# A change to a kernel

A Trainium2 kernel in raw Bass. Each change is traced through the code before it is run; then its result is given, and at the end why.

## The inputs

The reference program's inputs, by name, type and shape:

~~~text
L0_attn_a_x: float32 [2, 512, 256]
L0_attn_a_block_values: float32 [128, 64, 64, 16]
L0_attn_a_cols: int32 [128]
L0_attn_a_rows: int32 [128]
L0_attn_b_Wq: float32 [2048, 256]
L0_attn_b_Wk: float32 [512, 256]
L0_attn_b_Wv: float32 [512, 256]
L0_attn_b_Wo: float32 [256, 2048]
L0_attn_b_q_scale: float32 [128]
L0_attn_b_k_scale: float32 [128]
L0_ffn_gate_w: float32 [16, 256]
L0_ffn_w13: float32 [16, 352, 256]
L0_ffn_w2: float32 [16, 256, 176]
L0_ffn_sw13: float32 [704, 256]
L0_ffn_sw2: float32 [256, 352]
~~~

## The kernel

This version passes the check below. Parts that the changes do not touch are left out, as marked.

~~~python
from contextlib import ExitStack
import concourse.bass as bass
from concourse import mybir
F32 = mybir.dt.float32
F32R = mybir.dt.float32r
BF16 = mybir.dt.bfloat16
I32 = mybir.dt.int32
ALU = mybir.AluOpType
ACT = mybir.ActivationFunctionType
AX_X = mybir.AxisListType.X
P = 128
B, C, D = 2, 512, 256
NT = B * C // P
GC = C // P
KH = D // P
# ... lines 16 to 20 left out
OB, DB, RING = 8, 8, 6
NE, EI, TOPK = 16, 176, 6
# ... lines 23 to 27 left out
HALF = B * C // 2
HT = NT // 2
NH, NKV, HD = 16, 4, 128
REP = NH // NKV
NU = B * REP
NQ = C // P
POFF = [P * (j * (j + 1) // 2) for j in range(NQ + 1)]
TOFF = [P * sum(NQ - i for i in range(k)) for k in range(NQ + 1)]
FIRST_COLS = 2 * SHARED[0] + NE
FIRST_W2 = KH * FIRST_COLS
LN_EPS = 1e-5
QK_EPS = 1e-6
MASKED = -1e30
# ... lines 41 to 71 stand in the diff
    xt_hi, xt_lo = sb("xt_hi", [P, KH, B * C], F32R), sb("xt_lo", [P, KH, B * C], F32R)
    s = {n: cm(f"{tag}_{n}") for n in ("xt_ready", "xt_hi_done", "xt_lo_done")}
    def low_half(v, half):
        for kh in range(KH):
            b = half * KH + kh
            v.wait_ge(s["xt_hi_done"], b + 1)
            dst = slice(half * HALF, half * HALF + HALF)
            v.tensor_tensor(xt_lo[:, kh, dst], banks[b][:], xt_hi[:, kh, dst].bitcast(F32),
# ... lines 80 to 95 stand in the diff
        for b in range(halves[0] * KH, halves[-1] * KH + KH):
            half, kh = divmod(b, KH)
            a.wait_ge(s["xt_ready"], b + 1)
            a.activation(xt_hi[:, kh, half * HALF:half * HALF + HALF], banks[b][:], ACT.Copy)\
             .then_inc(s["xt_hi_done"], 1)
    return xt_hi, xt_lo, s["xt_hi_done"], s["xt_lo_done"], dict(first_half=first_half, low_half=low_half, tensor=tensor, scalar=scalar)
def first_ffn_weights(tag, cm, pm, prefetched):
    hi, lo, raw = pm["first_hi"][:], pm["first_lo"][:], pm["first_w"][:, 0:FIRST_W2]
    hi_done, lo_done = cm(f"{tag}_w13_hi_done"), cm(f"{tag}_w13_lo_done")
# ... lines 105 to 107 left out
    def low(g):
        g.wait_ge(hi_done, 1)
        g.tensor_tensor(lo, raw, hi.bitcast(F32), ALU.subtract).then_inc(lo_done, 1)
    return dict(round=round_high, low=low, hi=hi, lo=lo, hi_done=hi_done, lo_done=lo_done)
def conv_phase(nc, cm, pm, ps, ins, following, prefetch, first_weights):
    with ExitStack() as ctx:
# ... lines 114 to 116 left out
        DROW = ND * BS
# ... lines 118 to 120 left out
        xn = [shared[:, b * DB * DROW:b * DB * DROW + GC * D].rearrange("p (n t) -> p n t", n=GC) for b in range(B)]
# ... lines 122 to 146 left out
        stats, moments = sb("stats", [P, NT, 6], F32), sb("moments", [P, NT, 2], F32)
        var_eps, rstd = sb("var_eps", [P, NT], F32), sb("rstd", [P, NT], F32)
# ... lines 149 to 159 left out
        BANKS = 4
# ... lines 161 to 164 left out
        FIRST_BLOCKS = 14
# ... lines 166 to 181 left out
        def sync(sp):
# ... lines 183 to 186 left out
            def input_half(b):
                part = slice(b * GC, (b + 1) * GC)
                sp.dma_start(X[:, part, :].rearrange("p n t -> p (n t)"),
                             ins["x_tiles"][:, b * GC * D:(b + 1) * GC * D]).then_inc(x_in[b], 16)
            sp.dma_start(colrow[:, 0:1], ins["cols"].rearrange("(n a) -> n a", a=1)).then_inc(s["cr_in"], 16)
# ... lines 192 to 194 left out
            sp.dma_start(line[:, 0, :], ins["cols"].rearrange("(a n) -> a n", a=1)).then_inc(s["line_in"], 16)
# ... lines 196 to 204 left out
        def scalar(a):
            def round_input(i):
                if i == 0:
                    a.wait_ge(s["pads_ready"], 2)
                a.wait_ge(s["xn_ready"], GC * (i // 4 + 1))
                dst, src = copies(i)
                a.activation(dst(xc_hi), src, ACT.Copy).then_inc(s["xc_hi_done"], 1)
            def round_banks(st, banks=range(SB)):
# ... lines 213 to 215 left out
                for q in banks:
                    a.wait_ge(s["summed"], st * SB + q + 1)
                    sums, cols = ps[q % BANKS][:].rearrange("p (w o) -> p w o", o=OB), slice(q * OB, (q + 1) * OB)
                    a.activation(full[slot][:, :, cols], sums[:, NLOW:NW, :], ACT.Copy)
                    a.activation(ws_hi[slot][:, :, cols], sums[:, 0:NLOW, :], ACT.Copy).then_inc(s["ws_hi_done"], 1)
# ... lines 221 to 237 left out
            a.wait_ge(s["added"], 2 + 2 * NBLK)
# ... lines 239 to 243 left out
        def gpsimd(g):
            g.iota(pair_iota[:], pattern=[[NW // 2, 2], [NCB // 2, 2], [NCB, NCB // 2], [1, NCB // 2]], base=0,
                   channel_multiplier=0).then_inc(s["iota_done"], 1)
            g.memset(pm["minus_half"][:], -0.5).then_inc(s["const_done"], 1)
            g.memset(pm["ident"][:], 0.0).then_inc(s["const_done"], 1)
# ... lines 249 to 258 left out
            def clear_sums(parts):
                for q in parts:
# ... lines 261 to 263 left out
            for b in range(B):
                part = slice(b * GC, (b + 1) * GC)
                g.wait_ge(s["var_ready"], b + 1)
                g.tensor_tensor(rstd[:, part], var_eps[:, part], pm["minus_half"][:, part], ALU.pow)\
                 .then_inc(s["rstd_ready"], 1)
            g.wait_ge(s["xn_ready"], NT)
            clear_sums(range(3, ZEROED))
            g.wait_ge(s["rstd_ready"], B)
            for d in range(NDC):
                if d in (1, 2):
                    g.wait_ge(s["xc_lo_done"], 4 * d)
                if d >= 3:
                    g.wait_ge(s["added"], 2 + 2 * DB * (d - 2))
# ... lines 277 to 282 stand in the diff
            dst = X[:].rearrange("p (b g) t -> p g b t", b=B)[:, r]
            v.tensor_tensor(dst, dst, ps[4 + r][:].rearrange("p (b t) -> p b t", b=B), ALU.add)\
             .then_inc(s["x_added"], 1)
            v.wait_ge(s["x_added"], n + 1)
            following["statistics"](v, [following["order"].index(b * GC + r) for b in range(B)])
        def vector(v):
# ... lines 289 to 295 left out
            v.scalar_tensor_tensor(out=pair[:], in0=colrow_f[:, 0:1], scalar=float(NCB), in1=colrow_f[:, 1:2],
                                   op0=ALU.mult, op1=ALU.add).then_inc(s["pair_part"], 1)
# ... lines 298 to 320 left out
            def add_block(i, pairs):
# ... lines 322 to 324 left out
                for k in range(2):
# ... lines 326 to 328 left out
                    add = v.tensor_tensor(dst, dst, src, ALU.add)
                    add._wait_ge(s["added"], i * 2 + k + 1)
                    add.then_inc(s["added"], 1)
            def statistics(b):
                v.wait_ge(x_in[b], 16)
                for n in range(b * GC, (b + 1) * GC):
                    v.bn_stats(stats[:, n, :], X[:, n, :]).then_inc(s["stats_done"], 1)
            def variances(b):
                for n in range(b * GC, (b + 1) * GC):
                    v.wait_ge(s["stats_done"], n + 1)
                    v.bn_aggr(moments[:, n, :], stats[:, n, :]).then_inc(s["moments_done"], 1)
                v.wait_ge(s["moments_done"], (b + 1) * GC)
                part = slice(b * GC, (b + 1) * GC)
                v.tensor_scalar(var_eps[:, part], moments[:, part, 1], LN_EPS, None, ALU.add)                 .then_inc(s["var_ready"], 1)
            def normalize(b):
                v.wait_ge(s["rstd_ready"], b + 1)
                for n in range(b * GC, (b + 1) * GC):
                    v.tensor_scalar(xn[b][:, n - b * GC, :], X[:, n, :], moments[:, n, 0:1], rstd[:, n:n + 1],
                                    ALU.subtract, ALU.mult).then_inc(s["xn_ready"], 1)
# ... lines 348 to 358 left out
            v.scalar_tensor_tensor(out=line_sum[:], in0=line_f[:, 0, :], scalar=float(NCB // 2), in1=line_f[:, 1, :],
                                   op0=ALU.mult, op1=ALU.add).then_inc(s["cr_conv"], 1)
# ... lines 361 to 365 left out
            v.tensor_tensor(line_sum[:], line_sum[:], line_high[:, 0, :], ALU.add).then_inc(s["cr_conv"], 1)
            normalize(0)
            v.wait_ge(s["cr_conv"], 7)
            v.tensor_tensor(line_pair[:], line_sum[:], line_high[:, 1, :], ALU.add).then_inc(s["cr_conv"], 1)
# ... lines 370 to 381 left out
            v.sem_inc(s["added"], 2)
            v.wait_ge(s["cr_conv"], 8)
            pairs = load_pairs(0)
# ... lines 385 to 389 left out
            for i in range(2, FIRST_BLOCKS):
                add_block(i, pairs if i < DB else more)
            done, pairs = FIRST_BLOCKS, more
            for st in range(2, NPE):
                for q in range(SB):
                    low_banks(st, range(q, q + 1))
                    end = done + BANK_BLOCKS[st - 2][q]
                    edge = -(-done // DB) * DB
                    more = load_pairs(edge // DB) if edge < end else pairs
                    for i in range(done, end):
                        add_block(i, pairs if i < edge else more)
                    done, pairs = end, more
            for r in range(GC // 2):
                for st in range(NPE, NST):
                    low_sums(st, r)
            for n in range(2):
                add_rows(v, n)
# ... lines 407 to 412 stand in the diff
                for n in steps:
                    t.matmul(ps[4 + n % GC][:], zeros[:, 0:P], zeros[:], start=n < GC, stop=False)
# ... lines 415 to 429 left out
            def products(st, c, r, half=None):
                w, tap = pair_index(c, 2 * r), st * 2
                batch = slice(0, B) if half is None else slice(half, half + 1)
                bank = ps[4 + r][:, batch.start * D:batch.stop * D]
                hi, lo = (x[:, c, batch, bass.ds(tap, D)] for x in (xc_hi, xc_lo))
                w_hi, w_lo = (x[slot_of(st)][:, w:w + 2, :].rearrange("p c o -> p (c o)") for x in (ws_hi, ws_lo))
                for lhs, rhs in ((w_hi, hi), (w_lo, hi), (w_hi, lo)):
                    t.matmul(bank, lhs, rhs, start=False, stop=False)
# ... lines 438 to 467 left out
            def convolve_added():
                for st in range(NPE, NST):
                    convolve_piece(st, 0)
                    with t.If(flag != 0):
                        t.wait_ge(s["added"], 2 + 2 * NBLK)
# ... lines 473 to 493 left out
            for q in range(SB):
# ... lines 495 to 498 left out
                if q >= SB // 2:
                    for c, r in LOW_PAIRS[2 * q - SB:2 * q - SB + 2]:
                        products(0, c, r, 0)
            t.wait_ge(s["xc_lo_done"], 4 * B)
            for c, r in LOW_PAIRS:
                products(0, c, r, 1)
            finish_products(0)
            for st in range(2, NPE):
                sum_and_convolve(st, LAST_PACE if st == NPE - 1 else PACE)
            convolve_last_banks()
            convolve_added()
    def ended(e):
        e.wait_ge(s["conv_done"], GC)
    return (lambda v: add_rows(v, 3)), ended, (sync, scalar, gpsimd, vector, tensor)
def attention_weights(cm, pm):
    nq, nkv = KH * REP * HD, KH * 2 * HD
    q_hi, q_lo = (pm["held"][:, i * nq:(i + 1) * nq].rearrange("p (k f) -> p k f", k=KH) for i in range(2))
    kv_hi, kv_lo = (pm["held"][:, 2 * nq + i * nkv:2 * nq + (i + 1) * nkv].rearrange("p (k f) -> p k f", k=KH)
                    for i in range(2))
    s = {n: cm(f"qkv_{n}") for n in ("w_in", "wq_hi_done", "wq_lo_done", "wkv_hi_done", "wkv_lo_done")}
    def views(raw):
        both = raw[:].rearrange("p (k f) -> p k f", k=KH)
        return both[:, :, 0:REP * HD], both[:, :, REP * HD:(REP + 2) * HD]
# ... lines 522 to 528 left out
    def low_q(p, raw, g):
        p.wait_ge(s["wq_hi_done"], g + 1)
        p.tensor_tensor(q_lo, views(raw)[0], q_hi.bitcast(F32), ALU.subtract).then_inc(s["wq_lo_done"], 1)
    return dict(parts=(q_hi, q_lo, kv_hi, kv_lo), s=s, round_kv=round_kv, round_q=round_q, low_kv=low_kv, low_q=low_q)
def ffn_phase(nc, cm, pm, ps, ins, tag, factors, turn_banks, unfinished, prefetched, following, qkv, first_weights, ended, closing, out):
    with ExitStack() as ctx:
        sb = lambda n, s, d: ctx.enter_context(nc.sbuf_tensor(f"{tag}_{n}", s, d))
        xt_hi, xt_lo, xt_hi_done, xt_done, ln = layernorm_engines(tag, factors, [ps[i] for i in turn_banks], 2,
                                                               ctx, nc, cm, pm, ps)
        WC = KH * 2 * P
        wraw = [sb(f"wraw{i}", [P, WC + D], F32) for i in range(2)]
        w_hi = [sb(f"w_hi{i}", [P, WC + D], F32R) for i in range(2)]
        w_lo = [sb(f"w_lo{i}", [P, WC + D], F32R) for i in range(2)]
        act = [sb(f"act{i}", [P, HALF], F32) for i in range(2)]
# ... lines 543 to 548 left out
        gate_rows = sb("gate_rows", [P, B * C], F32)
        table = pm["spare"]
        qkv_raw = sb("qkv_raw", [P, KH * (REP + 2) * HD], F32) if qkv is not None else None
# ... lines 552 to 570 left out
        pg, pu, py = ps[0:4:2], ps[1:4:2], ps[4:8]
        order = factors["order"]
        closed = closing[0] + closing[1]
        A, LAST = NTILE - 2, NTILE - 1
# ... lines 575 to 577 left out
        def sync(sp):
# ... lines 579 to 598 left out
            if out is not None:
                for n, q in enumerate(closed):
                    sp.wait_ge(s["x_added"], n + 1)
# ... lines 602 to 605 left out
        def gate_up_weights(m, slot, rows, gu, k):
            out_rows = rows
            if isinstance(m, int) and m == 0:
                first = k * FIRST_COLS + gu * (rows + NE)
                out_rows = rows + NE if gu == 0 else rows
            else:
                first = (k * 2 + gu) * rows
# ... lines 613 to 623 left out
        def scalar(a):
# ... lines 625 to 636 left out
            def silu(n, half, rows, reuse, part=None):
                cols, _ = columns(part)
# ... lines 639 to 641 left out
                a.activation(act[half][0:rows, cols], pg[half][0:rows, cols], ACT.Silu).then_inc(s["act_done"], 1)
            def round_h(n, half, slot, rows, reuse, part=None):
                cols, k = columns(part)
# ... lines 645 to 647 left out
                a.activation(h_hi[slot][0:rows, cols], h_f[half][0:rows, cols], ACT.Copy).then_inc(s["h_hi_done"], 1)
# ... lines 649 to 652 left out
            def round_last():
                a.wait_ge(s["last_w_in"], 32)
                for cols in (slice(0, WC), slice(WC, WC + D)):
                    a.activation(last_hi[:, cols], last_raw[:, cols], ACT.Copy).then_inc(s["last_hi_done"], 1)
            def tile(m, par, u0, next_use, rows, next_rows, opened=False):
                if not opened:
                    silu(2 * m, 0, rows, not isinstance(m, int) or m >= 1)
                if not opened:
                    round_w13(m + 1, 1 - par, next_use, next_rows, not isinstance(m, int) or m >= 1)
                if isinstance(m, int) and m == NSH - 1:
                    round_last()
                round_h(2 * m, 0, u0, rows, not isinstance(m, int) or m >= 2)
                round_w2(m, par, rows, not isinstance(m, int) or m >= 2)
                if isinstance(m, int) and m == 0:
                    copy_logits(1)
                silu(2 * m + 1, 1, rows, not isinstance(m, int) or m >= 1)
                if isinstance(m, int) and m == NSH - 1:
                    a.wait_ge(s["gate_t"], TOKEN_WEIGHTS + 1)
                    a.activation(gate_rows[:, 0:HALF], pg[0][:], ACT.Copy).then_inc(s["gate_rows_ready"], 1)
# ... lines 672 to 680 stand in the diff
                if m == 1:
                    a.wait_ge(s["gate_v"], SHIFTED)
                    a.activation(lexp[:], lsh[:], ACT.Exp).then_inc(s["gate_a"], 1)
# ... lines 684 to 693 left out
            if qkv is not None:
# ... lines 695 to 707 left out
        def gpsimd(g):
# ... lines 709 to 724 left out
            def scale_set(n, half, st, part=None):
                cols, k = columns(part)
                gates = in_set(gate_rows[:], st)
                g.wait_ge(s["act_done"], n + 1 + k)
                if part is None:
                    dst, src = (x[half][:].rearrange("p (a c) -> p a c", a=2) for x in (scaled, act))
                else:
                    dst, src, gates = scaled[half][:, cols], act[half][:, cols], gates[:, part]
                g.tensor_tensor(dst, src, gates, ALU.mult).then_inc(s["scaled_done"], 1)
            def low_last():
                for k, cols in enumerate((slice(0, WC), slice(WC, WC + D))):
                    g.wait_ge(s["last_hi_done"], k + 1)
                    g.tensor_tensor(last_lo[:, cols], last_raw[:, cols], last_hi[:, cols].bitcast(F32), ALU.subtract)\
                     .then_inc(s["last_lo_done"], 1)
            def tile(m, par, routed, rows, next_rows):
                if routed:
                    scale(2 * m, 0)
                low_w13(m + 1, 1 - par, next_rows)
                low_w2(m, par, rows)
# ... lines 744 to 750 stand in the diff
            low_last()
            g.wait_ge(s["gate_rows_ready"], 2)
            with g.Fori(0, NRT // 2 - 1) as i:
# ... lines 754 to 759 left out
            if following is not None:
                qkv["low_q"](g, qkv_raw, 0)
            scale_set(n + 2, 0, 1)
            if following is not None:
# ... lines 764 to 766 left out
            if following is not None:
                following["powers"](g, 0)
        def tiles_of(n):
            return range(order[2 * closed[n]], order[2 * closed[n]] + 2)
        def add_tokens(v, n):
            q = closed[n]
            v.wait_ge(s["y_ready"], n + 1)
            dst = X[:, order[2 * q]:order[2 * q] + 2, :].rearrange("p t d -> p (t d)")
            v.tensor_tensor(dst, dst, py[q][:], ALU.add).then_inc(s["x_added"], 1)
        def last_tokens(v):
            for n in (2, 3):
                add_tokens(v, n)
            for n in (2, 3):
                v.wait_ge(s["x_added"], n + 1)
                following["statistics"](v, tiles_of(n))
        def vector(v):
            ln["first_half"](v, unfinished)
            ln["low_half"](v, 1)
            step = s["gate_v"]
            def spread(x, n=NE):
                return x[:].unsqueeze(2).to_broadcast([P, NT, n])
            def gate_shift():
                v.wait_ge(s["gate_t"], LOGITS + 1)
# ... lines 790 to 793 left out
            def gate_softmax():
                v.wait_ge(s["gate_a"], EXPONENTS)
                v.tensor_reduce(lsum[:], lexp[:], AX_X, ALU.add).then_inc(step, 1)
# ... lines 797 to 813 left out
            def gate_weights():
                v.wait_ge(step, 7 + 2 * NT)
                v.tensor_reduce(ssum[:], sel[:], AX_X, ALU.add).then_inc(step, 1)
                v.wait_ge(step, 8 + 2 * NT)
                v.tensor_scalar(ssum[:], ssum[:], 1e-20, None, ALU.add).then_inc(step, 1)
# ... lines 819 to 825 left out
            def hidden(n, half, rows, routed, part=None):
                cols, k = columns(part)
# ... lines 828 to 838 left out
            def low_hidden(n, half, slot, rows, part=None):
                cols, k = columns(part)
                v.wait_ge(s["h_hi_done"], n + 1 + k)
                v.wait_ge(s["h_ready"], n + 1 + k)
                v.tensor_tensor(h_lo[slot][0:rows, cols], h_f[half][0:rows, cols],
                                h_hi[slot][0:rows, cols].bitcast(F32), ALU.subtract).then_inc(s["h_lo_done"], 1)
# ... lines 845 to 871 left out
            if following is not None:
                for q in range(2):
                    v.wait_ge(s["x_added"], q + 1)
# ... lines 875 to 885 left out
        def tensor(t):
# ... lines 887 to 892 left out
            def gate_weights():
                t.wait_ge(s["comb_ready"], 1)
                t.wait_ge(s["h_ready"], 2 * NSH - 1)
                for half, bank in enumerate((pg[0], pu[0])):
                    for j in range(4):
                        mm = t.transpose(bank[:, j * P:(j + 1) * P],
                                         comb[:, 4 * half + j, :, :].rearrange("p r e -> p (r e)"), pm["ident"][:])
                    mm.then_inc(s["gate_t"], 1)
            def gate_up(n, half, m, slot, rows, reuse):
# ... lines 902 to 905 left out
                if isinstance(n, int) and n == 2:
                    t.wait_ge(s["gate_a"], LOGITS_COPIED + 1)
                tok = slice(half * HALF, (half + 1) * HALF)
                products = []
                for gu in range(2):
                    out_rows = gate_up_weights(m, slot, rows, gu, 0)[0]
                    vhi, vlo = ([gate_up_weights(m, slot, rows, gu, k)[1][part] for k in range(KH)] for part in range(2))
                    steps = [(w[k], xt_hi[:, k, tok]) for k in range(KH) for w in (vhi, vlo)]
                    steps += [(vhi[k], xt_lo[:, k, tok]) for k in range(KH)]
                    products += [(gu, q, out_rows, w, x) for q, (w, x) in enumerate(steps)]
                new_half = isinstance(n, int) and n < 2
# ... lines 917 to 922 stand in the diff
                        if q < 2 * KH and q % 2 == 0:
                            t.wait_ge(xt_hi_done, KH * n + q // 2 + 1)
                        elif q >= 2 * KH:
                            t.wait_ge(xt_done, KH * n + q - 2 * KH + 1)
                    mm = t.matmul((pg, pu)[gu][half][0:out_rows, :], w, x, start=q == 0, stop=q == 3 * KH - 1)
                mm.then_inc(s["gu_ready"], 1)
            def down(n, half, m, slot, hslot, rows, first):
# ... lines 930 to 933 left out
                for j in range(4):
                    tok = slice(j * P, (j + 1) * P)
                    bank = py[2 * half + j // 2][:, (j % 2) * D:(j % 2 + 1) * D]
                    trio = ((h_hi, vhi), (h_lo, vhi), (h_hi, vlo))
                    for q, (h, w) in enumerate(trio):
                        mm = t.matmul(bank, h[hslot][0:rows, tok], w, start=first and q == 0 and j % 2 == 0,
                                      stop=False, skip_group_check=True)
                mm.then_inc(s["down_done"], 1)
            def gate_up_set(n, half, weights, st):
                t.wait_ge(s["h_ready"], n - 1)
                whi, wlo = weights
                for gu in range(2):
                    vhi, vlo = ([x[:, (k * 2 + gu) * P:(k * 2 + gu + 1) * P] for k in range(KH)] for x in (whi, wlo))
                    steps = [(w[k], in_set(xt_hi[:, k, :], st)) for k in range(KH) for w in (vhi, vlo)]
                    steps += [(vhi[k], in_set(xt_lo[:, k, :], st)) for k in range(KH)]
                    for q, (w, x) in enumerate(steps):
                        mm = t.matmul((pg, pu)[gu][half][:], w, x, start=q == 0, stop=q == 3 * KH - 1)
                mm.then_inc(s["gu_ready"], 1)
            def down_set(hslot, weights, pairs, last):
                whi, wlo = (x[:, WC:WC + D] for x in weights)
                for p, q in pairs:
                    for j in range(2):
                        tok = slice((2 * p + j) * P, (2 * p + j + 1) * P)
                        for k, (h, w) in enumerate(((h_hi, whi), (h_lo, whi), (h_hi, wlo))):
                            mm = t.matmul(py[q][:, j * D:(j + 1) * D], h[hslot][:, tok], w, start=False,
                                          stop=last and k == 2, skip_group_check=True)
                    if last:
                        mm.then_inc(s["y_ready"], 1)
# ... lines 962 to 969 stand in the diff
                    gate_weights()
                if n >= 2:
# ... lines 972 to 979 left out
            before, at, last = ((w_hi[(A - 1) % 2], w_lo[(A - 1) % 2]), (w_hi[A % 2], w_lo[A % 2]), (last_hi, last_lo))
# ... lines 981 to 983 left out
            gate_up_set(n, 0, at, 0)
# ... lines 985 to 991 left out
            gate_up_set(n + 2, 0, at, 1)
            t.wait_ge(s["w2_lo_done"], A + 1)
            t.wait_ge(s["h_lo_done"], n + 1)
            down_set(2, at, list(enumerate(closing[0])), False)
            t.wait_ge(s["h_lo_done"], n + 2)
            down_set(3, last, list(enumerate(closing[0])), True)
# ... lines 998 to 1001 left out
            down_set(4, at, list(enumerate(closing[1])), False)
            for part in range(2):
                t.wait_ge(s["h_lo_done"], n + 4 + part)
                down_set(5, last, [(part, closing[1][part])], True)
    def ended_ffn(e):
        e.wait_ge(s["y_ready"], 4)
    return last_tokens, ended_ffn, (sync, scalar, gpsimd, vector, tensor)
def attention_phase(nc, cm, pm, ps, ins, factors, unfinished, qkv, following, prefetch, first_weights, ended):
    with ExitStack() as ctx:
        sb = lambda n, s, d: ctx.enter_context(nc.sbuf_tensor(f"at_{n}", s, d))
        xt_hi, xt_lo, xt_hi_done, xt_done, ln = layernorm_engines("at", factors, [ps[i] for i in (4, 6, 5, 7)], 3, ctx, nc, cm, pm,
                                                               ps)
        GW = (REP + 2) * HD
        wraw = sb("wraw", [P, KH * GW], F32)
        wq_hi, wq_lo, wkv_hi, wkv_lo = qkv["parts"]
        oraw = sb("oraw", [P, REP * D], F32)
# ... lines 1018 to 1021 left out
        ksq = sb("ksq", [P, NT, HD], F32)
        kn = sb("kn", [P, NT, HD], F32)
        kt_hi, kt_lo = sb("kt_hi", [P, B, C], F32R), sb("kt_lo", [P, B, C], F32R)
        v_hi, v_lo = sb("v_hi", [P, NT, HD], F32R), sb("v_lo", [P, NT, HD], F32R)
        qt_hi, qt_lo = sb("qt_hi", [P, 2, C], F32R), sb("qt_lo", [P, 2, C], F32R)
        qsq = sb("qsq", [P, 2, C], F32)
# ... lines 1028 to 1040 left out
        S_BANK = ((0, 0), (0, P), (1, 0), (2, 0))
        QSUM_COL = 3 * P
        Q_BANK, T_BANK, O_BANK = 3, 4, 7
# ... lines 1044 to 1058 left out
        def sync(sp):
# ... lines 1060 to 1064 left out
            with sp.Fori(1, NKV) as g:
                sp.wait_ge(s["wq_lo_done"], g)
# ... lines 1067 to 1069 left out
        def scalar(a):
# ... lines 1071 to 1073 left out
            def square_keys(g, banks):
                for q in banks:
                    a.wait_ge(s["kv_ready"], g * 4 + (q + 1))
# ... lines 1077 to 1081 left out
            def round_values(g, banks=range(4)):
                for q in banks:
                    kv = kv_bank(g, q)[:].rearrange("p (t f) -> p t f", t=2)
                    a.activation(v_hi[:, 2 * q:2 * q + 2, :], kv[:, :, HD:2 * HD], ACT.Copy).then_inc(s["v_hi_done"], 1)
            def query(g, u):
                a.wait_ge(s["q_ready"], g * NU + (u + 1))
                a.activation(qsq[:, u % 2, :], ps[Q_BANK][:], ACT.Square).then_inc(s["qsq_done"], 1)
                a.activation(qt_hi[:, u % 2, :], ps[Q_BANK][:], ACT.Copy).then_inc(s["qt_hi_done"], 1)
# ... lines 1090 to 1099 left out
            def group_steps(g, ks, last):
                for k in ks:
                    score, turn, value, ahead = steps_of(k)
                    if score is not None:
                        sl = score % 2
                        for j in reversed(range(NQ)):
# ... lines 1106 to 1109 left out
                            bank, col = S_BANK[j]
# ... lines 1111 to 1128 left out
                    if k == 1:
                        a.wait_ge(s["o_in"], g * 16 + 16)
                        a.wait_ge(s["acc_free"], g * 4 + 4)
# ... lines 1132 to 1162 left out
        def gpsimd(p):
# ... lines 1164 to 1167 left out
                    p.tensor_tensor(krs[:, part], ksum_eps[:, part], pm["minus_half"][:, part], ALU.pow)\
# ... lines 1169 to 1171 left out
                p.tensor_tensor(qrs[:, u % 2, :], qsum[:, u % 2, :], pm["minus_half"][:, 0:NQ], ALU.pow)\
# ... lines 1173 to 1175 left out
            def low_output_weights(g, part):
                p.wait_ge(s["wo_hi_done"], g + 1)
                heads = slice(part * REP // 2, (part + 1) * REP // 2)
                cols = slice(heads.start * D, heads.stop * D)
# ... lines 1180 to 1195 left out
            factors["powers"](p, 1)
            key_factors(0, (0,))
            query_factor(0, 0)
            key_factors(0, (1,))
            with p.Fori(0, NKV - 1) as g:
                group(g, False)
# ... lines 1202 to 1207 stand in the diff
            v.tensor_tensor(dst, dst, ps[Y_BANKS[last][q]][:], ALU.add).then_inc(s["acc_free"], 1)
        def last_output(v):
            add_output(v, NKV - 1, 3, True)
            v.wait_ge(s["acc_free"], 4 * NKV + 4)
            following["statistics"](v, range(NT - 2, NT))
        def vector(v):
            def key_sums(g, b):
                v.wait_ge(s["ksum_done"], g * NT + NQ * (b + 1))
                part = slice(b * NQ, (b + 1) * NQ)
                v.tensor_scalar(ksum_eps[:, part], ksum[:, part], 1.0 / HD, QK_EPS, ALU.mult, ALU.add)\
# ... lines 1218 to 1265 left out
            def maxima(g, u, tiles):
                sl = u % 2
                for j in tiles:
                    bank, col = S_BANK[j]
# ... lines 1270 to 1286 left out
            def group_steps(g, ks, pending):
                for k in ks:
                    score, turn, value, ahead = steps_of(k)
                    first = opening(g) and k == 0
# ... lines 1291 to 1329 left out
            def group(g, last):
# ... lines 1331 to 1343 left out
                if last:
                    v.wait_ge(s["acc_free"], g * 4 + 6)
                    following["statistics"](v, range(HT))
                    following["variances"](v, 0)
                add_output(v, g, 2, last)
                if not last:
                    query_sum(g + 1, 0)
                    group_steps(g + 1, (0, 1), True)
# ... lines 1352 to 1358 stand in the diff
            v.sem_inc(s["acc_free"], 4)
            key_sums(0, 0)
            ln["low_half"](v, 1)
            normal_keys(0, 0)
# ... lines 1363 to 1368 left out
            with v.Fori(0, NKV - 1) as g:
                v.wait_ge(s["acc_free"], g * 4 + 4)
                group(g, False)
            v.wait_ge(s["acc_free"], 4 * NKV)
            group(NKV - 1, True)
        def tensor(t):
            def triple(dst, lhs, rhs, start, stop, in_opened_bank=False):
                (lh, ll), (rh, rl) = lhs, rhs
                for q, (l, r) in enumerate(((lh, rh), (ll, rh), (lh, rl))):
# ... lines 1378 to 1380 left out
            def keys_and_values(g, banks):
                for q in banks:
                    for j in range(2):
                        tok = slice((2 * q + j) * P, (2 * q + j + 1) * P)
                        for k in range(KH):
                            m = triple(kv_bank(g, q)[:, j * 2 * HD:(j + 1) * 2 * HD],
# ... lines 1387 to 1407 stand in the diff
                    t.wait_ge(s["qt_lo_done"], g * NU + u)
                tok = slice(b * C, (b + 1) * C)
                col = slice(h * HD, (h + 1) * HD)
                for k in range(KH):
                    m = triple(ps[Q_BANK][:], (wq_hi[:, k, col], wq_lo[:, k, col]),
                               (xt_hi[:, k, tok], xt_lo[:, k, tok]), k == 0, k == KH - 1)
                m.then_inc(s["q_ready"], 1)
# ... lines 1415 to 1430 left out
            def open_group(g):
                for b in range(B):
                    turn_keys(g, b)
                t.wait_ge(s["wq_lo_done"], g + 1)
                query(g, 0)
            def group_steps(g, ks, last, pending=False):
                def scores(u):
# ... lines 1438 to 1440 left out
                    def diagonal(j):
                        bank, col = S_BANK[j]
# ... lines 1443 to 1447 left out
                    for j in reversed(range(NQ)):
                        bank, col = S_BANK[j]
# ... lines 1450 to 1485 left out
                for k in ks:
# ... lines 1487 to 1505 left out
                    if k == 1:
                        t.wait_ge(s["acc_free"], g * 4 + 3)
                        t.wait_ge(s["v_lo_done"], g * 4 + 4)
                    if k == 2:
                        t.wait_ge(s["acc_free"], g * 4 + 4)
# ... lines 1511 to 1529 left out
            def project(g, q, last=False, tiles=(0, 1)):
                b, j0 = divmod(2 * q, NQ)
                t.wait_ge(s["ot_lo_done"], g * NU + (REP * (b + 1)))
                for j in tiles:
                    tok = slice((j0 + j) * P, (j0 + j + 1) * P)
# ... lines 1535 to 1540 left out
            def group(g, last):
# ... lines 1542 to 1547 left out
                else:
# ... lines 1549 to 1551 left out
                    project(g, 2)
                    t.wait_ge(s["kt_lo_done"], g * B + 2 * B)
                    query_sum(g + 1, 0)
# ... lines 1555 to 1568 stand in the diff
            with t.Fori(0, NKV - 1) as g:
                group(g, False)
            group(NKV - 1, True)
    def ended_attention(e):
        e.wait_ge(s["y_ready"], 4 * NKV)
    return last_output, ended_attention, (sync, scalar, gpsimd, vector, tensor)
def build(nc, ins, out):
    with ExitStack() as ctx:
        cm = lambda n: ctx.enter_context(nc.semaphore(n))
        sb = lambda n, s, d: ctx.enter_context(nc.sbuf_tensor(n, s, d))
        ps = [ctx.enter_context(nc.psum_tensor(f"bank{i}", [P, 512], F32)) for i in range(8)]
        pm = {
            "X": sb("X", [P, NT, D], F32),
            "xn": sb("xn", [P, NT, D], F32),
            "ident": sb("ident", [P, P], F32),
# ... lines 1584 to 1588 left out
            "moments": sb("moments", [P, NT, 2], F32),
            "var_eps": sb("var_eps", [P, NT], F32),
            "rstd": sb("rstd", [P, NT], F32),
# ... lines 1592 to 1595 left out
            "minus_half": sb("minus_half", [P, B * NCB], F32),
            "held": sb("held", [P, 4 * KH * REP * HD], F32R),
        }
# ... lines 1599 to 1606 stand in the diff
            sp.dma_start(pm["first_w"][:, 0:FIRST_W2], ins["sw13_0"]).then_inc(first_in, 16)
            sp.dma_start(pm["first_w"][0:rows, FIRST_W2:FIRST_W2 + D], ins["sw2"][0:rows, :]).then_inc(first_in, 16)
        prefetch = [(first_ffn, lambda e: e.wait_ge(first_in, 32)),
                    (first_ffn, lambda e: e.wait_ge(first_in, 64))]
        first = [first_ffn_weights(tag, cm, pm, prefetch[i][1]) for i, tag in enumerate(("f1", "f2"))]
        rest, ended, conv = conv_phase(nc, cm, pm, ps, ins, factors[0], prefetch[0], first[0])
        rest, ended, ffn1 = ffn_phase(nc, cm, pm, ps, ins, "f1", factors[0], (6, 7, 4, 5), rest, prefetch[0],
                                      factors[1], qkv, first[0], ended, ((0, 2), (1, 3)), None)
        rest, ended, attention = attention_phase(nc, cm, pm, ps, ins, factors[1], rest, qkv, factors[2], prefetch[1],
                                                 first[1], ended)
        rest, ended, ffn2 = ffn_phase(nc, cm, pm, ps, ins, "f2", factors[2], (4, 5, 6, 7), rest, prefetch[1],
                                      None, None, first[1], ended, ((0, 1), (2, 3)), out)
        block = ctx.enter_context(nc.Block())
# ... lines 1620 to 1649 left out
def kernel(**inputs):
# ... lines 1651 to 1676 left out
    for m, rows in enumerate(SHARED):
        parts = [shared13[0, r0:r0 + rows], shared13[1, r0:r0 + rows]]
# ... lines 1679 to 1684 left out
    for name, value in layouts.items():
        value = np.ascontiguousarray(value)
        arrays[f"in_{name}"] = value
        ins[name] = nc.dram_tensor(f"in_{name}", value.shape, mybir.dt.from_np(value.dtype), kind="ExternalInput").ap()
# ... lines 1689 to 1691 left out
~~~

## The check

Each version is built for the chip and then run in the instruction-level simulator with its race detector on. The run must end, and the outputs must be finite and agree with the reference within bounds. A version can fail by a data race, a semaphore race, a deadlock, NaN or inf, wrong values, a read of memory that it has not written, or a refusal by the build. The simulator fills memory that was never written with NaN and refuses most reads of bytes that still belong to an earlier tile. The race detector takes semaphore waits and drains, with what follows from them, as order. Queue order serves between TensorE's matmuls and transposes, except in the row-tile case below; on another engine it does not order a compute instruction's write after an earlier compute instruction's read, whatever the distance. It also counts as data races, when nothing orders them, two engines on one PSUM bank and 32-partition quadrant, reads included; two matmuls from different row tiles of one tiling mode into one bank and quadrant; and two Pool instructions in which different Q7 cores both read or both write the same 16 partitions, the cores being counted from each operand's start partition. A wait on an engine's compute instruction covers its earlier compute instructions. Most reads of SBUF or PSUM bytes last written under another tensor's name are refused, padding included.

## Change 1, to the kernel above

~~~diff
--- before.py
+++ after.py
@@ -41,31 +41,36 @@
 def keep_busy(t, pm, bank, count):
     for _ in range(count):
         t.matmul(bank[:], pm["zeros"][:, 0:P], pm["zeros"][:], start=True, stop=True)
-def layernorm_factors(tag, cm, pm, order):
+def layernorm_factors(tag, cm, pm, order, parts):
     stats, moments, var_eps, rstd, X, xn = (pm[n] for n in ("stats", "moments", "var_eps", "rstd", "X", "xn"))
     s = {n: cm(f"{tag}_{n}") for n in ("stats_done", "moments_done", "var_ready", "rstd_ready", "xn_ready")}
     def statistics(v, positions):
         for n in positions:
             v.bn_stats(stats[:, n, :], X[:, order[n], :]).then_inc(s["stats_done"], 1)
-    def variances(v, half):
-        part = slice(half * HT, half * HT + HT)
-        v.wait_ge(s["stats_done"], half * HT + HT)
-        for n in range(half * HT, half * HT + HT):
+    def positions(part):
+        return range(NT)[parts[part]]
+    def through(part):
+        return sum(len(positions(i)) for i in range(part + 1))
+    def variances(v, part):
+        cols = parts[part]
+        v.wait_ge(s["stats_done"], through(part))
+        for n in positions(part):
             v.bn_aggr(moments[:, n, :], stats[:, n, :]).then_inc(s["moments_done"], 1)
-        v.wait_ge(s["moments_done"], half * HT + HT)
-        v.tensor_scalar(var_eps[:, part], moments[:, part, 1], LN_EPS, None, ALU.add).then_inc(s["var_ready"], 1)
-    def powers(g, half):
-        part = slice(half * HT, half * HT + HT)
-        g.wait_ge(s["var_ready"], half + 1)
-        g.tensor_tensor(rstd[:, part], var_eps[:, part], pm["minus_half"][:, part], ALU.pow)\
+        v.wait_ge(s["moments_done"], through(part))
+        v.tensor_scalar(var_eps[:, cols], moments[:, cols, 1], LN_EPS, None, ALU.add).then_inc(s["var_ready"], 1)
+    def powers(g, part):
+        cols = parts[part]
+        g.wait_ge(s["var_ready"], part + 1)
+        g.tensor_tensor(rstd[:, cols], var_eps[:, cols], pm["minus_half"][:, cols], ALU.pow)\
          .then_inc(s["rstd_ready"], 1)
-    def normalize(v, half):
-        v.wait_ge(s["rstd_ready"], half + 1)
-        for n in range(half * HT, half * HT + HT):
+    def normalize(v, part):
+        v.wait_ge(s["rstd_ready"], part + 1)
+        for n in positions(part):
             v.tensor_scalar(xn[:, n, :], X[:, order[n], :], moments[:, n, 0:1], rstd[:, n:n + 1],
                             ALU.subtract, ALU.mult).then_inc(s["xn_ready"], 1)
     return dict(statistics=statistics, variances=variances, powers=powers, normalize=normalize,
-                xn_ready=s["xn_ready"], order=order)
+                xn_ready=s["xn_ready"], order=order, last=len(parts) - 1,
+                ready_order=[n for part in range(len(parts)) for n in positions(part)])
 def layernorm_engines(tag, factors, banks, fillers, ctx, nc, cm, pm, ps):
     sb = lambda n, s, d: ctx.enter_context(nc.sbuf_tensor(f"{tag}_{n}", s, d))
     xn = pm["xn"]
@@ -80,16 +85,18 @@
                             ALU.subtract).then_inc(s["xt_lo_done"], 1)
     def first_half(v, unfinished):
         unfinished(v)
-        factors["variances"](v, 1)
+        factors["variances"](v, factors["last"])
         low_half(v, 0)
-        factors["normalize"](v, 1)
+        factors["normalize"](v, factors["last"])
     def tensor(t, half):
-        t.wait_ge(factors["xn_ready"], HT * half + HT)
-        for kh in range(KH):
-            b = half * KH + kh
-            for j in range(HT):
-                m = t.transpose(banks[b][:, j * P:(j + 1) * P], xn[:, HT * half + j, kh * P:(kh + 1) * P], pm["ident"][:])
-            m.then_inc(s["xt_ready"], 1)
+        for done in range(HT * half, HT * half + HT):
+            n = factors["ready_order"][done]
+            cols = slice((n - HT * half) * P, (n - HT * half + 1) * P)
+            t.wait_ge(factors["xn_ready"], done + 1)
+            for kh in range(KH):
+                m = t.transpose(banks[half * KH + kh][:, cols], xn[:, n, kh * P:(kh + 1) * P], pm["ident"][:])
+                if done == HT * half + HT - 1:
+                    m.then_inc(s["xt_ready"], 1)
         if half == 0:
             keep_busy(t, pm, ps[0], fillers)
     def scalar(a, halves=range(2)):
@@ -277,6 +284,7 @@
                 g.dma_start(raw_d[d % 3], ins["wtaps"][d].rearrange("p (n f) -> p n f", n=DB)).then_inc(raw_d_in[d % 3], 16)
             first_weights["low"](g)
             following["powers"](g, 0)
+            following["powers"](g, 1)
         def add_rows(v, n):
             r = LAST_ORDER[n]
             v.wait_ge(s["conv_done"], n + 1)
@@ -407,6 +415,8 @@
             following["variances"](v, 0)
             following["normalize"](v, 0)
             add_rows(v, 2)
+            following["variances"](v, 1)
+            following["normalize"](v, 1)
         def tensor(t):
             t.wait_ge(s["zeros_ready"], 1)
             def open_accumulators(steps):
@@ -672,9 +682,9 @@
                 round_h(2 * m + 1, 1, u0 + 1, rows, not isinstance(m, int) or m >= 2)
             rows_of = list(SHARED) + [P] * NRT
             ln["scalar"](a, (0,))
+            ln["scalar"](a, (1,))
             ended(a)
             round_w13(1, 1, 1, rows_of[1], False)
-            ln["scalar"](a, (1,))
             silu(0, 0, rows_of[0], False)
             copy_logits(0)
             for m in range(NSH):
@@ -744,7 +754,7 @@
                 if routed:
                     scale(2 * m + 1, 1)
             rows_of = list(SHARED) + [P] * NRT
-            factors["powers"](g, 1)
+            factors["powers"](g, factors["last"])
             g.wait_ge(factors["xn_ready"], NT)
             for m in range(NSH):
                 tile(m, m % 2, False, rows_of[m], rows_of[m + 1])
@@ -917,6 +927,8 @@
                 if new_half:
                     products.sort(key=lambda p: (p[1] >= 2 * KH, p[0], p[1]))
                 for gu, q, out_rows, w, x in products:
+                    if isinstance(n, int) and n == 0 and gu == 0 and q == 2 * KH:
+                        ln["tensor"](t, 1)
                     if isinstance(n, int) and n == 2 and gu == 1 and q == 0:
                         turn_logits()
                     if new_half and gu == 0:
@@ -962,8 +974,6 @@
             ln["tensor"](t, 0)
             for n in range(2 * NSH):
                 gate_up(n, n % 2, n // 2, (n // 2) % 2, SHARED[n // 2], n >= 2)
-                if n == 0:
-                    ln["tensor"](t, 1)
                 if n == 3:
                     t.wait_ge(s["gate_v"], SHIFTED)
                 if n == 2 * NSH - 1:
@@ -1202,6 +1212,7 @@
             group(NKV - 1, True)
             first_weights["low"](p)
             following["powers"](p, 0)
+            following["powers"](p, 1)
         def add_output(v, g, q, last=False):
             v.wait_ge(s["y_ready"], g * 4 + (q + 1))
             dst = X[:, 2 * q:2 * q + 2, :].rearrange("p t d -> p (t d)")
@@ -1352,7 +1363,9 @@
                 else:
                     v.wait_ge(s["acc_free"], g * 4 + 7)
                     following["statistics"](v, range(HT, NT - 2))
+                    following["variances"](v, 1)
                     following["normalize"](v, 0)
+                    following["normalize"](v, 1)
             ln["first_half"](v, unfinished)
             v.wait_ge(s["scale_in"], 32)
             v.tensor_tensor(kq_scale[:], scales[:, 0:1], scales[:, 1:2], ALU.mult).then_inc(s["scale_ready"], 1)
@@ -1387,21 +1400,36 @@
                                        (xt_hi[:, k, tok], xt_lo[:, k, tok]),
                                        (wkv_hi[:, k, :], wkv_lo[:, k, :]), k == 0, k == KH - 1)
                     m.then_inc(s["kv_ready"], 1)
-            def first_keys_and_values(banks, high_ready, low_ready):
-                def products(q, pairs, first, last):
-                    steps = [(j, k, x, w) for j in range(2) for k in range(KH) for x, w in pairs]
-                    for n, (j, k, x, w) in enumerate(steps):
+            def first_keys_and_values(banks, ready, between=None):
+                def products(q, k, pairs, first, last):
+                    steps = [(j, x, w) for j in range(2) for x, w in pairs]
+                    for n, (j, x, w) in enumerate(steps):
                         tok = slice((2 * q + j) * P, (2 * q + j + 1) * P)
                         m = t.matmul(kv_bank(0, q)[:, j * 2 * HD:(j + 1) * 2 * HD], x[:, k, tok], w[:, k, :],
                                      start=first and n == 0, stop=last and n == len(steps) - 1,
                                      skip_group_check=True)
                     return m
-                t.wait_ge(xt_hi_done, high_ready)
-                for q in banks:
-                    products(q, ((xt_hi, wkv_hi), (xt_hi, wkv_lo)), True, False)
-                t.wait_ge(xt_done, low_ready)
-                for q in banks:
-                    products(q, ((xt_lo, wkv_hi),), False, True).then_inc(s["kv_ready"], 1)
+                for k in range(KH):
+                    t.wait_ge(xt_hi_done, ready + k + 1)
+                    for q in banks:
+                        products(q, k, ((xt_hi, wkv_hi), (xt_hi, wkv_lo)), k == 0, False)
+                if between is not None:
+                    between()
+                for k in range(KH):
+                    t.wait_ge(xt_done, ready + k + 1)
+                    for q in banks:
+                        m = products(q, k, ((xt_lo, wkv_hi),), False, k == KH - 1)
+                        if k == KH - 1:
+                            m.then_inc(s["kv_ready"], 1)
+            def first_query(low):
+                tok, col = slice(0, C), slice(0, HD)
+                steps = [(k, wq_hi, xt_lo) for k in range(KH)] if low else \
+                        [(k, w, xt_hi) for k in range(KH) for w in (wq_hi, wq_lo)]
+                for n, (k, w, x) in enumerate(steps):
+                    m = t.matmul(ps[Q_BANK][:], w[:, k, col], x[:, k, tok], start=not low and n == 0,
+                                 stop=low and n == len(steps) - 1)
+                if low:
+                    m.then_inc(s["q_ready"], 1)
             def query(g, u):
                 b, h = divmod(u, REP)
                 if u >= 1:
@@ -1555,14 +1583,14 @@
                     group_steps(g + 1, (0, 1), False, pending=True)
             ln["tensor"](t, 0)
             t.wait_ge(s["wkv_lo_done"], 1)
-            first_keys_and_values((0, 1), KH, KH)
+            t.wait_ge(s["wq_lo_done"], 1)
+            first_keys_and_values((0, 1), 0, lambda: first_query(False))
             ln["tensor"](t, 1)
-            t.wait_ge(s["wq_lo_done"], 1)
-            query(0, 0)
-            first_keys_and_values((2,), 2 * KH, 2 * KH)
+            first_query(True)
+            first_keys_and_values((2,), KH)
             turn_keys(0, 0)
             query_sum(0, 0)
-            first_keys_and_values((3,), 2 * KH, 2 * KH)
+            first_keys_and_values((3,), KH)
             t.wait_ge(s["v_lo_done"], 2)
             t.wait_ge(s["kt_lo_done"], 1)
             group_steps(0, (0, 1), False)
@@ -1599,8 +1627,11 @@
         qkv = attention_weights(cm, pm)
         natural = tuple(range(NT))
         lower_rows_first = tuple(b * GC + r for pair in ((2, 3), (0, 1)) for b in range(B) for r in pair)
-        factors = [layernorm_factors(tag, cm, pm, order)
-                   for tag, order in (("f1", lower_rows_first), ("at", natural), ("f2", natural))]
+        half = slice(0, HT)
+        factors = [layernorm_factors(tag, cm, pm, order, parts) for tag, order, parts in (
+            ("f1", lower_rows_first, (half, slice(HT, NT, 2), slice(HT + 1, NT, 2))),
+            ("at", natural, (half, slice(HT, NT))),
+            ("f2", natural, (half, slice(HT, NT - 2), slice(NT - 2, NT))))]
         first_in = cm("first_in")
         def first_ffn(sp):
             rows = SHARED[0]
~~~

### Trace

1. Hunks in order.
- `layernorm_factors`: halves become `parts`. New helpers `positions` and `through`, strided columns of `moments`, `var_eps` and `rstd`, new keys `last` and `ready_order`.
- `layernorm_engines`: `first_half` uses part `last`. `tensor` waits on `xn_ready` tile by tile and writes each tile into both banks of the half.
- Conv Pool: adds `powers` 1. Conv Vector: adds `variances` 1 and `normalize` 1 after `add_rows(v, 2)`.
- FFN Scalar: `ln["scalar"](a, (1,))` moves before `ended(a)`. FFN Pool: `powers` of `last`.
- FFN Tensor: `ln["tensor"](t, 1)` moves inside `gate_up` n=0, before gu=0, q=2*KH.
- Attention Pool and Vector: part 1 of the next factors is treated early.
- Attention Tensor: `first_keys_and_values` is split by k, with `first_query` in `ps[Q_BANK]` (bank 3).
- `build`: the part lists.

2. Do the parts cover every tile? NT=1024/128=8, HT=4, KH=2. For f1 the parts are {0..3}, {4,6}, {5,7}, with `ready_order` 0,1,2,3,4,6,5,7 and `through` = 4,6,8. For at they are {0..3}, {4..7}. For f2 they are {0..3}, {4,5}, {6,7}. Each is complete, and the first half comes first, so `done` in 4..7 always names n in 4..7 and `cols` stays within 0..512.

3. Do the f1 statistics exist when `variances` 1 reads them? `lower_rows_first` evaluates to (2,3,6,7,0,1,4,5). Rows r=0 are X tiles 0 and 4, at positions 4 and 6; rows r=1 are tiles 1 and 5, at positions 5 and 7. So part 1 is r=0 and part 2 is r=1. `LAST_ORDER` is left out; with 2,3,0,1 the third `add_rows` gives `stats_done` = 6, which equals `through(1)`. The wait then covers positions 4 and 6. The part lists fit that order.

4. Do the Pool counts end? Conv: `powers` 0 waits for `var_ready` 1 and `powers` 1 for 2. Vector gives them from `variances` 0 and 1, and `normalize(v, 1)` waits for `rstd_ready` 2. FFN Pool's `powers(last=2)` waits for `var_ready` 3, given in `first_half`. Then `xn_ready` runs 4, 6, 8. Vector never waits on something that only its own later code gives, and Pool handles the parts in the same order. The strided operands are SBUF with `minus_half` sliced alike, all legal.

5. Half 1 of the f1 transposes. `turn_banks` is (6, 7, 4, 5), so half 1 has `banks[2]`=ps[4] and `banks[3]`=ps[5]. At done=4, n=4: `t.wait_ge(factors["xn_ready"], done + 1)` waits for 5. Then kh=0 writes ps[4] columns 0..127 and kh=1 writes ps[5] columns 0..127. At done=5, n=6: it waits for 6 and writes columns 256..383 of both banks. Both banks are written before any wait for part 2.

6. Who still reads ps[4] or ps[5] then? `add_rows(v, n)` reads `ps[4 + r][:]` with r=`LAST_ORDER[n]`. The last one, n=3, is returned as `rest` and is run in f1 by `unfinished(v)` inside `first_half`. By step 3 its r is 1, hence ps[5] (were 0 and 1 exchanged, ps[4]; done=4 writes that too). Vector's order is `add_rows(v, 2)`, `variances` 1, `normalize` 1 giving `xn_ready` 5 and 6, and only then `add_rows(v, 3)` reading ps[5].

In the old code the transposes waited for `xn_ready` 8, given by `normalize(v, 1)` after `unfinished(v)`, and that covered the read. The new wait for 5 does not.

7. Does another wait on Tensor cover that read? Before the transposes of half 1, Tensor passes `ln["tensor"](t, 0)` (xn_ready up to 4), the fillers on ps[0], and the high products of `gate_up` n=0. The sort key puts all q<4 of both gu first. Those wait with `t.wait_ge(xt_hi_done, KH * n + q // 2 + 1)`, values 1 and 2. `xt_hi_done` comes from Scalar, whose `ln["scalar"](a, (0,))` waits only for `xt_ready`, so it brings nothing from the Vector add.

`ln["tensor"](t, 1)` stands before the `xt_done` wait at q=4. That wait would have covered `add_rows(v, 3)`, since `low_half(v, 0)` follows `unfinished(v)`, but it comes too late. `ended` concerns `conv_done`, which Tensor itself gives and which says nothing about Vector reads. Lines 902 to 905 are left out. The seen users of `gate_up` suggest weight and reuse waits there; the first weights' low part comes from Pool and does not rest on `add_rows` 3.

8. What follows? Vector's read of ps[5] (PSUM, 128 partitions) and Tensor's transposes into ps[5] have no order in either direction. The transposes would overwrite finished convolution sums before they are added to X. The Trainium skill's PSUM page says that TensorE writing while VectorE reads one bank and quadrant is a collision, even at disjoint columns. The values may come out right if Vector happens to be early, since the add is near and Tensor has eight products to do first, but no wait or drain here gives the detector an edge.

9. The f2 border has the same form. `turn_banks` (4, 5, 6, 7) puts half 1 in ps[6] and ps[7]. `normalize` 1 of tiles 4 and 5 now runs before `last_output`, whose `add_output(v, NKV - 1, 3, True)` reads `Y_BANKS[last][3]`. `Y_BANKS` is left out; if that entry is 6 or 7, the same race occurs again.

At the attention border, "at" has two parts. Its second `normalize` stays after `unfinished(v)`, so `xn_ready` 5 follows both `last_tokens` adds. That one is clean.

10. Scalar's move before `ended(a)`: it waits for `xt_ready` 3 and 4, given by Tensor inside `gate_up` 0, which waits for `xn_ready` 8 from Vector. Vector's `first_half` needs `xt_hi_done` 1 and 2, given by Scalar's first call. There is no cycle. Tensor has left conv by then, so f1 buffers are no more exposed to conv's products than before.

11. Attention start: `first_query(False)` opens bank 3 with start at n=0 and `first_query(True)` closes it with stop, 4+2 products in all. `wq_lo_done` 1 is waited for before. The low waits `ready + k + 1` are 1,2 and then 3,4, equal to the old last values. `kv_ready` gets one increment per bank at k=1. The k=0 start clears the bank's bits once, and the second j column block overwrites where its bits are clear. `kv_bank` is left out, so its distance from bank 3 is not shown. Nothing here comes before the f1 border.

12. Weighing: the fault met first is at the conv to f1 border, Tensor's transposes of tiles 4 and 6 into ps[4] and ps[5] against Vector's last `add_rows`. The missing order exists on every schedule. The possible f2 repeat comes later, and no deadlock or build refusal was found. The forecast is a data race on a PSUM bank.

Verdict before the run: it fails with a data race (chance of passing: 7 in 100).

### Result

The version failed with a data race.

~~~text
PsumBankConflict: PSUM bank conflict (core 0): PE WRITE(bank5) and the earlier DVE READ(bank5) both use PSUM bank 5, partitions 0-31, and nothing orders them: the earlier instruction is DVE instruction #375 and engine PE is only synchronized with DVE instructions through #373.
Prior Instruction I-3896 : DVE TensorTensor wait:S[cv_conv_done]>=4 out=[dt.float32@X_set+256:[[2048, 128], [1024, 2], [1, 256]]] in=[dt.float32@X_set+256:[[2048, 128], [1024, 2], [1, 256]], dt.float32@bank5_set:[[512, 128], [1, 512]]] op=AluOpType.add  update:S[cv_x_added]++1
Current Instruction I-6267 :  PE Matmult out=[dt.float32@bank5_set:[[512, 128], [1, 128]]] in=[dt.float32@ident_set:[[128, 128], [1, 128]], dt.float32@xn_set+1152:[[2048, 128], [1, 128]]] start_tensor_calc=True stop_tensor_calc=True is_transpose=True tile_size=(128, 128) tile_position=(0, 0) 
~~~

## Trying a fix

Steps 6 to 8 found it: DVE #375 is the last `add_rows` reading bank5, I-6267 the half-1 transpose; PE knows DVE only through #373. A wait on `stats_done` at `NT` follows that add, and also covers step 9's possible f2 repeat.

~~~diff
--- before.py
+++ after.py
@@ -70,5 +70,5 @@
                             ALU.subtract, ALU.mult).then_inc(s["xn_ready"], 1)
     return dict(statistics=statistics, variances=variances, powers=powers, normalize=normalize,
-                xn_ready=s["xn_ready"], order=order, last=len(parts) - 1,
+                xn_ready=s["xn_ready"], stats_done=s["stats_done"], order=order, last=len(parts) - 1,
                 ready_order=[n for part in range(len(parts)) for n in positions(part)])
 def layernorm_engines(tag, factors, banks, fillers, ctx, nc, cm, pm, ps):
@@ -90,4 +90,6 @@
         factors["normalize"](v, factors["last"])
     def tensor(t, half):
+        if half == 1:
+            t.wait_ge(factors["stats_done"], NT)
         for done in range(HT * half, HT * half + HT):
             n = factors["ready_order"][done]
~~~

All three `unfinished` functions take their last statistics after their last PSUM add, so count 8 orders every half-1 transpose behind those reads. It comes before the last `variances`, so tiles of the earlier part can still be turned first. Vector needs nothing from half 1 to reach that count, so no cycle arises. What remains is a second fault hidden by the first, likely in the reordered attention opening, whose `kv_bank` is left out. Chance of passing: 83 in 100.

The patched version passed the check.

The run passed, so the wait for `stats_done` at `NT` orders every half-1 transpose behind the last `add_rows`, and the patch cures the fault; the patched version was not run on a chip. It gives up the overlap of tiles 4 and 6's transposes with that add and the last statistics, bank 4's clean ones included. The run showed no second fault, in the attention opening or elsewhere.

## Why change 1 failed

Before the change, Tensor's half 1 waited for `xn_ready` 8, whose last increments followed `unfinished(v)`; that one wait also guarded the bank's reuse. The deciding rule is the check's: two engines on one PSUM bank and quadrant need an order. The Trainium skill's PSUM page makes such a pair a hardware collision when both access the bank at the same time. A chip is exposed to that and to overwritten sums, depending on timing (not run).

The trace in hindsight. Steps 5 to 7 decided it, and they hold: both banks are written after a wait for 5, while the last add comes after `normalize` 1.

Step 3 guessed the left-out `LAST_ORDER`; the message settles that its last entry is 1. Step 12 names ps[4] beside ps[5]; only the second was in conflict. Step 7 left the unprinted lines of `gate_up` open; the message shows that they give no order.

Step 9's f2 repeat rests on the left-out `Y_BANKS` and was not reached. The patched version covers it whichever bank that entry names: `last_output` raises `stats_done` to 7 and 8 only after its wait for `acc_free` 4·4+4 = 20.

To carry over. When one wait on a final count is split into waits on earlier counts, list every other access the final count also ordered, here the last PSUM read before the bank's reuse, and check that each one that needs the order still has it.
